# A change to a kernel

A Trainium2 kernel in raw Bass. Each change is traced through the code before it is run; then its result is given, and at the end why.

## The inputs

From the reference program:

~~~python
kernel_name = 'mk_xattn_ffn_d1_seqx_r2_2a8f8b'
~~~

The reference program's inputs, by name, type and shape:

~~~text
x: float32 [32, 256, 512]
ctx_1024: float32 [32, 256, 512]
mask_SxS2_bk0: bool [256, 256]
L0_xattn_wq: float32 [512, 512]
L0_xattn_bq: float32 [512]
L0_xattn_wk: float32 [512, 512]
L0_xattn_bk: float32 [512]
L0_xattn_wv: float32 [512, 512]
L0_xattn_bv: float32 [512]
L0_xattn_wo: float32 [512, 512]
L0_xattn_bo: float32 [512]
L0_ffn_w_gate: float32 [512, 8]
L0_ffn_c_fc: float32 [8, 512, 1536]
L0_ffn_c_proj: float32 [8, 768, 512]
~~~

## The kernel

This version passes the check below. Parts that the changes do not touch are left out, as marked.

~~~python
import concourse.bass as bass
from concourse import mybir
F32 = mybir.dt.float32
F32R = mybir.dt.float32r
BF16 = mybir.dt.bfloat16
I32 = mybir.dt.int32
U32 = mybir.dt.uint32
U8 = mybir.dt.uint8
ALU = mybir.AluOpType
ACT = mybir.ActivationFunctionType
X_AXIS = mybir.AxisListType.X
P = 128
BATCH, SEQ, D = 32, 256, 512
HEADS, DK = 16, 32
TILES = SEQ // P
DC = D // P
HPC = P // DK
TOKENS = BATCH * SEQ
EXPERTS, TOP_K, CAPACITY = 8, 2, 2048
DFF = 3 * D
GATE = DFF // 2
MC = GATE // P
SLOTS = CAPACITY // P
CHUNK = 512
CT = CHUNK // P
CHUNKS = CAPACITY // CHUNK
PIECE = 2
PIECES = MC // PIECE
LN_EPS = 1e-5
MASKED = 1e9
OVER = float(1 << 20)
SCALE = float(DK) ** -0.5
LAG = 3
PASSES = ((0, 0), (0, 1), (1, 0))
HALVES = 2
STACKED = 16 * len(PASSES) * HPC
W_ORDER = (1, 0, 2, 3)
def need(eng, sem, value):
    if isinstance(value, int) and value <= 0:
        return
    eng.wait_ge(sem, value)
def is_step(n, number):
    return isinstance(n, int) and n == number
def settle(eng):
    eng.nop(nofuse=True)
def attention_block(nc, x, ctx_t, mask, w_attn, b_qk, b_v, b_o, w_gate, out, xn2_rows, table):
    from contextlib import ExitStack
    x_rows = x.rearrange("(b t p) d -> b p t d", t=TILES, p=P)
    out_rows = out[0:TOKENS, :].rearrange("(b t p) d -> b p t d", t=TILES, p=P)
    xn2_out = xn2_rows[0:TOKENS, :].rearrange("(b t p) d -> b p t d", t=TILES, p=P)
    with ExitStack() as stack:
        def sb(name, shape, dt=F32):
            return stack.enter_context(nc.sbuf_tensor(name, shape, dt))
        def ps(name, shape):
            return stack.enter_context(nc.psum_tensor(name, shape, F32))
        def sem(name):
            return stack.enter_context(nc.semaphore(name))
        w_hi = sb("w_hi", [P, 4, DC, D], F32R)
        w_lo = sb("w_lo", [P, 4, DC, D], F32R)
        w_parts = (w_hi, w_lo)
        wg = sb("wg", [P, DC, EXPERTS])
        bias_qk = sb("bias_qk", [P, 2, DC])
        bias_v = sb("bias_v", [P, D])
        bias_o = sb("bias_o", [P, D])
        mask_u8 = sb("mask_u8", [P, TILES, SEQ], U8)
        mask_add = sb("mask_add", [P, TILES, SEQ])
        row_any = sb("row_any", [P, TILES])
        ident = sb("ident", [P, P])
        before = sb("before", [P, P], BF16)
        ones = sb("ones", [P, P], BF16)
        expert_ids = sb("expert_ids", [P, EXPERTS])
        list_base = sb("list_base", [P, TILES, EXPERTS])
        half_pow = sb("half_pow", [P, TILES])
        tok_ids = sb("tok_ids", [P, TILES])
        default_rec = sb("default_rec", [P, SLOTS, 2], I32)
        xin = sb("xin", [P, 2, TILES, D])
        xn = sb("xn", [P, TILES, D])
        xt = [sb("xt_hi", [P, DC, SEQ], F32R), sb("xt_lo", [P, DC, SEQ], F32R)]
        x_bo = sb("x_bo", [P, TILES, D])
        zeros = x_bo[:, 0, :]
        cin = sb("cin", [P, DC, SEQ])
        ct = [sb("ct_hi", [P, 2, DC, SEQ], F32R), sb("ct_lo", [P, 2, DC, SEQ], F32R)]
        qk = [sb("qk_hi", [P, 2, DC, SEQ], F32R), sb("qk_lo", [P, 2, DC, SEQ], F32R)]
        stacks = [sb(f"{name}_stack", [len(PASSES) * DK, DC, HPC, SEQ], F32R) for name in "qk"]
        v = sb("v", [P, 2, TILES, D])
        scores_sb = sb("scores_sb", [P, 4, TILES, SEQ])
        neg_scores = scores_sb[:, 0:2]
        probs_t = scores_sb[:, 2:4]
        probs = sb("probs", [P, 4, TILES, SEQ])
        low = sb("low", [P, 4, TILES])
        row_sum = sb("row_sum", [P, 4, TILES])
        row_inv = sb("row_inv", [P, 4, TILES])
        at = [sb("at_hi", [P, DC, SEQ], F32R), sb("at_lo", [P, DC, SEQ], F32R)]
        x2_xn2 = sb("x2_xn2", [P, 2, TILES, D])
        x2, xn2 = x2_xn2[:, 0], x2_xn2[:, 1]
        x2t = x2.rearrange("p t (c i) -> p (t c) i", i=SEQ)
        w_raw = [a.rearrange("p a t (c i) -> p (a t c) i", i=i).rearrange("p (c j) i -> p c (j i)", j=D // i)
                 for a, i in ((x2_xn2, D), (probs, SEQ), (v, D), (scores_sb, SEQ))]
        stats = sb("stats", [P, 2, TILES, 6])
        moments = sb("moments", [P, 2, TILES, 2])
        shifted = sb("shifted", [P, 2, TILES])
        rstd = sb("rstd", [P, 2, TILES])
        logits = sb("logits", [P, TILES, EXPERTS])
        top = sb("top", [P, TILES, 8])
        top_at = sb("top_at", [P, TILES, 8], U32)
        top_id = sb("top_id", [P, TILES, TOP_K])
        chosen = sb("chosen", [P, TILES, TOP_K, EXPERTS])
        member = sb("member", [P, TILES, EXPERTS], BF16)
        members_before = sb("members_before", [P, EXPERTS], BF16)
        fall = sb("fall", [P, TILES, 8])
        weight_exp = sb("weight_exp", [P, TILES, 8])
        weight_sum = sb("weight_sum", [P, TILES])
        weight_inv = sb("weight_inv", [P, TILES])
        over = sb("over", [P, TILES, EXPERTS])
        place = sb("place", [P, TILES, EXPERTS])
        place_k = sb("place_k", [P, TILES, TOP_K, EXPERTS])
        place_f = sb("place_f", [P, TILES, TOP_K])
        place_i = sb("place_i", [P, TILES, TOP_K], I32)
        rec = sb("rec", [P, TILES, TOP_K, 2], I32)
        scores_ps = [ps(f"scores_ps{i}", [P, TILES, SEQ]) for i in range(2)]
        probs_t_ps = [ps(f"probs_t_ps{i}", [P, TILES, SEQ]) for i in range(2)]
        attn_ps = [ps(f"attn_ps{i}", [P, 512]) for i in range(2)]
        bank_a = ps("bank_a", [P, 512])
        bank_b = ps("bank_b", [P, 512])
        setup_loaded = sem("setup_loaded")
# ... lines 126 to 153 left out
        masked = sem("masked")
        exped = sem("exped")
        inverted = sem("inverted")
        normed = sem("normed")
        turned = sem("turned")
        turned_copied = sem("turned_copied")
        attended = sem("attended")
        at_hi_done = sem("at_hi_done")
        at_split = sem("at_split")
        wo_full = sem("wo_full")
        x2_ready = sem("x2_ready")
# ... lines 165 to 184 left out
        def steps(eng, step):
            for n in range(-2, LOOPED):
                step(n, n % 2)
            with eng.Fori(LOOPED // 2, (BATCH - 3) // 2) as j:
                step(j * 2 + 1, 1, inner=True)
                step(j * 2 + 2, 0, inner=True)
            for n in range(BATCH - 3, BATCH + 1):
                step(n, n % 2)
        X, Y = 0, 1
        QK_AT = {1: (1, 0, Y), 2: (1, 1, X), 7: (0, 0, X), 9: (0, 1, Y)}
        WEIGHTS_AT = {5: 2, 6: 3}
        LOOPED = 3
        def bank_of(role, p):
            return (bank_a, bank_b)[(role + p) % 2]
        def has(n, inner, ahead):
            return inner or 0 <= n + ahead < BATCH
        def load_c(eng, n):
            need(eng, ct_split, n * DC)
            settle(eng)
            eng.dma_start(cin[:, :, :], ctx_t[n]).then_inc(c_loaded, 16)
        def load_x(eng, n, p):
            need(eng, xn_ready, n - 1)
            need(eng, xbo_ready, (n - 1) * TILES)
            settle(eng)
            eng.dma_start(xin[:, p, :, :], x_rows[n]).then_inc(x_loaded[p], 16)
        with nc.Block() as block:
            @block.sync
            def _(sp):
                def load_w(i):
                    sp.dma_start(w_raw[i], w_attn[W_ORDER[i]]).then_inc(w_loaded[i], 16)
                def stack_heads(which, n, half):
                    chunks = slice(half * DC // HALVES, (half + 1) * DC // HALVES)
                    need(sp, scored, (n - 1) * HEADS + (half + 1) * HEADS // HALVES)
                    settle(sp)
                    sp.wait_ge((q_ready, k_ready)[which], n * DC + (half + 1) * DC // HALVES)
                    for r in range(HPC):
                        for i, parts in enumerate(PASSES):
                            source = qk[parts[which]][r * DK:(r + 1) * DK, which, chunks, :]
                            sp.dma_start(stacks[which][i * DK:(i + 1) * DK, chunks, r, :].bitcast(F32),
                                         source.bitcast(F32)).then_inc(stacked[which][half], 16)
                def step(n, p, inner=False):
                    if is_step(n, -2):
# ... lines 227 to 241 left out
                        sp.dma_start(xn2_rows[TOKENS:TOKENS + P, :], zeros).then_inc(defaults_stored, 16)
                        return
                    if has(n, inner, 0):
                        stack_heads(1, n, 1)
# ... lines 246 to 254 left out
            def _(pool):
# ... lines 256 to 274 left out
                def records(count, i):
                    t, k = divmod(i, TOP_K)
                    pool.wait_ge(rec_ready, count)
                    settle(pool)
                    nc.gpsimd.indirect_dma_start(
                        out=table[:, :],
                        out_offset=bass.IndirectOffsetOnAxis(ap=place_i[:, t, k:k + 1].bitcast(U32), axis=0),
                        in_=rec[:, t, k, :], in_offset=None, bounds_check=EXPERTS * CAPACITY - 1,
                        oob_is_err=False).then_inc(rec_stored, 16)
                def root(which, count, var_done, shift_done, rstd_done):
                    pool.wait_ge(var_done, count)
                    settle(pool)
                    nc.gpsimd.tensor_scalar(shifted[:, which, :], moments[:, which, :, 1], LN_EPS, 0.0,
                                            ALU.add, ALU.add).then_inc(shift_done, 1)
                    pool.wait_ge(shift_done, count)
                    nc.gpsimd.tensor_tensor(rstd[:, which, :], shifted[:, which, :], half_pow[:, :],
                                            ALU.pow).then_inc(rstd_done, 1)
                def step(n, p, inner=False):
                    q = 1 - p
                    for s in range(HEADS):
                        g = n * HEADS + s
                        if (s == 0 and has(n, inner, -1)) or (s > 0 and has(n, inner, 0)):
                            r = (s - 1) % 4
                            pool.wait_ge(inverted, g)
                            settle(pool)
                            for t in range(TILES):
                                last = nc.gpsimd.tensor_scalar(probs[:, r, t, :], probs[:, r, t, :],
                                                               row_inv[:, r, t:t + 1], 1.0, ALU.mult, ALU.mult)
                            last.then_inc(normed, 1)
# ... lines 304 to 318 left out
                        if s in (6, 8) and has(n, inner, 0):
# ... lines 320 to 326 left out
                            nc.gpsimd.tensor_tensor(x_bo[:, t, :], xin[:, p, t, :], bias_o[:, :],
                                                    ALU.add).then_inc(xbo_ready, 1)
                        if s == (8 if is_step(n, -2) else 13) and has(n, inner, 2):
                            root(0, n + 3, ln1_var, ln1_shift, ln1_rstd)
                        if s < TILES * TOP_K and has(n, inner, -2):
# ... lines 332 to 335 left out
                for i in range(TILES * TOP_K):
                    records(BATCH, i)
                pool.wait_ge(rec_stored, 16 * TILES * TOP_K * BATCH)
            @block.scalar
            def _(act):
                def step(n, p, inner=False):
                    q = 1 - p
                    heads = has(n, inner, 0)
                    proj = has(n, inner, 1)
                    tail = has(n, inner, -1)
                    def weights_hi(i):
                        m = W_ORDER[i]
                        act.wait_ge(w_loaded[i], 16)
                        nc.scalar.activation(w_hi[:, m, :, :], w_raw[i], ACT.Copy,
                                             scale=1.0 if m else -SCALE).then_inc(w_hi_done, 1)
                    if is_step(n, -2):
                        weights_hi(0)
                        weights_hi(1)
                    def attn_hi(group, slot):
                        act.wait_ge(attended, group * HPC + HPC)
                        if slot == 0:
                            need(act, wo_full, n * TILES)
                        nc.scalar.copy(at[0][:, slot, :], attn_ps[slot % 2][:, 0:SEQ]).then_inc(at_hi_done, 1)
                    for s in range(HEADS):
                        g = n * HEADS + s
                        if tail if s < LAG else heads:
                            act.wait_ge(turned, g - LAG + 1)
                            need(act, attended, g - LAG - 1)
                            r = (s - LAG) % 2
                            nc.scalar.copy(probs_t[:, r], probs_t_ps[r][:, :, :]).then_inc(turned_copied, 1)
                        if s == 14 and tail:
                            act.wait_ge(fall_ready, n)
                            nc.scalar.activation(weight_exp[:, :, :], fall[:, :, :], ACT.Exp).then_inc(weight_exped, 1)
                        if heads:
                            act.wait_ge(masked, g + 1)
                            need(act, turned, g - 3)
                            for t in range(TILES):
                                last = nc.scalar.activation(probs[:, s % 4, t, :], neg_scores[:, s % 2, t, :],
                                                            ACT.Exp, scale=-1.0, bias=low[:, s % 4, t:t + 1],
                                                            accum_out=row_sum[:, s % 4, t:t + 1])
                            last.then_inc(exped, 1)
                        if s in (0, 3) and proj:
                            t = s // 3
                            if t == 0:
                                need(act, q_full, (n + 1) * 2)
                            act.wait_ge(xt_full, (n + 1) * TILES + t + 1)
                            nc.scalar.copy(xt[0][:, :, t * P:(t + 1) * P], bank_of((X, Y)[t], p)[:, :].rearrange(
                                "p (c i) -> p c i", c=DC)).then_inc(xt_hi_done, 1)
                        if s in QK_AT and proj:
                            which, half, role = QK_AT[s]
                            act.wait_ge((q_full, k_full)[which], (n + 1) * 2 + half + 1)
                            need(act, stacked[which][half], (n + 1) * STACKED)
                            if is_step(n, -1):
                                act.wait_ge(dve_const, 4)
                                act.wait_ge(setup_loaded, 80)
                            for i in range(2):
                                m = half * 2 + i
                                nc.scalar.activation(qk[0][:, which, m, :],
                                                     bank_of(role, p)[:, i * SEQ:(i + 1) * SEQ], ACT.Identity,
                                                     bias=bias_qk[:, which, m:m + 1]).then_inc(qk_hi_done[which], 1)
                        if is_step(n, -1) and s in WEIGHTS_AT:
                            weights_hi(WEIGHTS_AT[s])
                        if s == LAG and tail:
                            attn_hi(n * DC - 1, DC - 1)
                        if s > LAG and (s - LAG) % HPC == 0 and heads:
                            attn_hi(n * DC + (s - LAG) // HPC - 1, (s - LAG) // HPC - 1)
                        if s in (9, 11) and tail:
                            t = (s - 9) // 2
                            act.wait_ge(x2_stored, n * 16)
                            act.wait_ge(x2t_full, n * TILES - TILES + t + 1)
                            nc.scalar.copy(x2t[:, :, t * P:(t + 1) * P], bank_of(X, p)[:, :].rearrange(
                                "p (c i) -> p c i", c=DC)).then_inc(x2t_ready, 1)
                        if s == 14 and has(n, inner, 3):
                            load_c(act, n + 3)
                        if s == 6 and tail:
                            act.wait_ge(x2_ready, n * TILES)
                            settle(act)
                            act.dma_start(out_rows[n - 1], x2).then_inc(x2_stored, 16)
                        if s == 12 and tail:
                            act.wait_ge(xn2_ready, n)
                            settle(act)
# ... lines 417 to 421 left out
            def _(dve):
                nc.vector.memset(ones[:, :], 1.0).then_inc(dve_const, 1)
                nc.vector.memset(members_before[:, :], 0.0).then_inc(dve_const, 1)
                ROUTE = 16
                LN = 4
                def moments_of(which, chain, base, source, var_done):
                    for t in range(TILES):
                        nc.vector.bn_stats(stats[:, which, t, :], source[:, t, :]).then_inc(chain, 1)
                    dve.wait_ge(chain, base + TILES)
                    settle(dve)
                    for t in range(TILES):
                        last = nc.vector.bn_aggr(moments[:, which, t, :], stats[:, which, t, :])
                    last.then_inc(var_done, 1)
                def normalise(which, source, dst, done):
                    for t in range(TILES):
                        last = nc.vector.tensor_scalar(dst[:, t, :], source[:, t, :], moments[:, which, t, 0:1],
                                                       rstd[:, which, t:t + 1], ALU.subtract, ALU.mult)
                    last.then_inc(done, 1)
                def step(n, p, inner=False):
                    q = 1 - p
                    heads = has(n, inner, 0)
                    proj = has(n, inner, 1)
                    tail = has(n, inner, -1)
                    def split_w(i):
                        m = W_ORDER[i]
                        dve.wait_ge(w_hi_done, i + 1)
                        nc.vector.scalar_tensor_tensor(w_lo[:, m, :, :], w_raw[i], 1.0 if m else -SCALE,
                                                       w_hi[:, m, :, :].bitcast(F32), ALU.mult,
                                                       ALU.subtract).then_inc(w_split, 1)
                    def v_out(t):
                        dve.wait_ge(v_full, (n + 1) * TILES + t + 1)
                        if t == 0:
                            need(dve, attended, n * HEADS)
                        nc.vector.tensor_tensor(v[:, q, t, :], bank_of(Y, p)[:, :], bias_v[:, :],
                                                ALU.add).then_inc(v_ready, 1)
                    def attn_lo(group, slot):
                        dve.wait_ge(at_hi_done, group + 1)
                        nc.vector.tensor_tensor(at[1][:, slot, :], attn_ps[slot % 2][:, 0:SEQ],
                                                at[0][:, slot, :].bitcast(F32), ALU.subtract).then_inc(at_split, 1)
                    for s in range(HEADS):
                        g = n * HEADS + s
                        if heads:
                            dve.wait_ge(scored, g + 1)
                            need(dve, exped, g - 1)
                            settle(dve)
                            for t in range(TILES):
                                last = nc.vector.tensor_tensor_reduce(
                                    out=neg_scores[:, s % 2, t, :], in0=scores_ps[s % 2][:, t, :],
                                    in1=mask_add[:, t, :], scale=row_any[:, t:t + 1], scalar=3e38,
                                    op0=ALU.add, op1=ALU.min, accum_out=low[:, s % 4, t:t + 1])
                            last.then_inc(masked, 1)
                        if (s == 0 and tail) or (s > 0 and heads):
                            r = (s - 1) % 4
                            dve.wait_ge(exped, g)
                            need(dve, normed, g - 4)
                            nc.vector.reciprocal(row_inv[:, r, :], row_sum[:, r, :]).then_inc(inverted, 1)
                        if s in (1, 4) and proj:
                            t = s // 3
                            dve.wait_ge(xt_hi_done, (n + 1) * TILES + t + 1)
                            nc.vector.tensor_tensor(xt[1][:, :, t * P:(t + 1) * P],
                                                    bank_of((X, Y)[t], p)[:, :].rearrange("p (c i) -> p c i", c=DC),
                                                    xt[0][:, :, t * P:(t + 1) * P].bitcast(F32),
                                                    ALU.subtract).then_inc(xt_split, 1)
                        if s - 1 in QK_AT and proj:
                            which, half, role = QK_AT[s - 1]
                            dve.wait_ge(qk_hi_done[which], (n + 1) * DC + half * 2 + 2)
                            for i in range(2):
                                m = half * 2 + i
                                nc.vector.scalar_tensor_tensor(
                                    qk[1][:, which, m, :], bank_of(role, p)[:, i * SEQ:(i + 1) * SEQ],
                                    bias_qk[:, which, m:m + 1], qk[0][:, which, m, :].bitcast(F32), ALU.add,
                                    ALU.subtract).then_inc((q_ready, k_ready)[which], 1)
                        if s == 0 and tail:
                            attn_lo(n * DC - 2, DC - 2)
                        if is_step(n, -1) and s in WEIGHTS_AT:
                            split_w(WEIGHTS_AT[s])
                        if s == LAG and tail:
                            attn_lo(n * DC - 1, DC - 1)
                        if s > LAG + 1 and (s - LAG) % HPC == 1 and heads:
                            attn_lo(n * DC + (s - LAG) // HPC - 1, (s - LAG) // HPC - 1)
                        if s in (4, 5) and tail:
                            t = s - 4
                            dve.wait_ge(wo_full, n * TILES - TILES + t + 1)
# ... lines 505 to 507 left out
                            nc.vector.tensor_tensor(x2[:, t, :], bank_of((X, Y)[t], p)[:, :], x_bo[:, t, :],
                                                    ALU.add).then_inc(x2_ready, 1)
                        if s == 6 and tail:
                            dve.wait_ge(x2_ready, n * TILES)
                            settle(dve)
                            need(dve, xn2_ready, n - 1)
                            moments_of(1, ln2_step, (n - 1) * TILES, x2, ln2_var)
                        if s == 8 and tail:
                            dve.wait_ge(ln2_rstd, n)
                            need(dve, xn2_stored, (n - 1) * 16)
# ... lines 518 to 521 left out
                        if s == 12 and has(n, inner, 2):
# ... lines 523 to 525 left out
                            moments_of(0, ln1_step, (n + 2) * TILES, xin[:, p], ln1_var)
                        if s == 13 and tail:
                            base = (n - 1) * ROUTE
                            dve.wait_ge(logits_full, n)
# ... lines 530 to 556 left out
                            nc.vector.tensor_tensor(member[:, :, :], chosen[:, :, 0, :], chosen[:, :, 1, :],
                                                    ALU.add).then_inc(member_ready, 1)
                        if s == 14 and tail:
                            base = (n - 1) * ROUTE + 7
                            dve.wait_ge(weight_exped, n)
# ... lines 562 to 571 left out
                            dve.wait_ge(route_step, base + 4)
                            nc.vector.tensor_scalar(tok_ids[:, :], tok_ids[:, :], float(SEQ), None,
                                                    ALU.add).then_inc(route_step, 1)
                        if s == 14 and has(n, inner, 2):
# ... lines 576 to 578 left out
                        if s == 15 and proj:
                            v_out(1)
                        if s == 15 and tail:
                            base = (n - 1) * ROUTE + 12
                            dve.wait_ge(place_full, n)
# ... lines 584 to 620 left out
                steps(dve, step)
            @block.tensor
            def _(pe):
                pe.wait_ge(pool_const, 11)
                def transposed(bank, source, t, done):
                    for c in range(DC):
                        last = nc.tensor.transpose(bank[:, c * P:(c + 1) * P], source[:, t, c * P:(c + 1) * P],
                                                   ident[:, :])
                    last.then_inc(done, 1)
                def columns(bank, i, m, matrix, rhs):
                    first = True
                    for c in range(DC):
                        for a, b in PASSES:
                            last = nc.tensor.matmul(bank[:, i * SEQ:(i + 1) * SEQ],
                                                    w_parts[a][:, matrix, c, m * P:(m + 1) * P], rhs[b][:, c, :],
                                                    start=first, stop=(c == DC - 1 and (a, b) == PASSES[-1]))
                            first = False
                    return last
                def rows(bank, matrix, lhs, t, done, chunks=range(DC), split=None, base=0):
                    first = chunks[0] == 0
                    for c in chunks:
                        if split is not None:
                            pe.wait_ge(split, base + c + 1)
                        for a, b in PASSES:
                            last = nc.tensor.matmul(bank[:, :], lhs[a][:, c, t * P:(t + 1) * P],
                                                    w_parts[b][:, matrix, c, :],
                                                    start=first, stop=(c == DC - 1 and (a, b) == PASSES[-1]))
                            first = False
                    if chunks[-1] == DC - 1:
                        last.then_inc(done, 1)
                def step(n, p, inner=False):
                    q = 1 - p
                    heads = has(n, inner, 0)
                    proj = has(n, inner, 1)
                    tail = has(n, inner, -1)
                    xt_rhs = [part[:, :, :] for part in xt]
                    ct_rhs = [part[:, q, :, :] for part in ct]
                    for s in range(HEADS):
                        g = n * HEADS + s
                        if heads:
                            if s % (HEADS // HALVES) == 0:
                                for which in range(2):
                                    pe.wait_ge(stacked[which][s * HALVES // HEADS], (n + 1) * STACKED)
                            need(pe, masked, g - 1)
                            for t in range(TILES):
                                last = nc.tensor.matmul(scores_ps[s % 2][:, t, :],
                                                        stacks[0][:, s // HPC, s % HPC, t * P:(t + 1) * P],
                                                        stacks[1][:, s // HPC, s % HPC, :], start=True, stop=True)
                            last.then_inc(scored, 1)
                        if tail if s < LAG else heads:
                            pe.wait_ge(normed, g - LAG + 1)
                            h = (s - LAG) % HEADS
                            for u in range(TILES):
                                for t in range(TILES):
                                    last = nc.tensor.transpose(probs_t_ps[h % 2][:, u, t * P:(t + 1) * P],
                                                               probs[:, h % 4, t, u * P:(u + 1) * P],
                                                               ident[:, :])
                            last.then_inc(turned, 1)
                        if tail if s <= LAG else heads:
                            h = (s - LAG - 1) % HEADS
                            par, of = (p, n) if s > LAG else (q, n - 1)
                            c, r = h // HPC, (h % HPC) * DK
                            pe.wait_ge(turned_copied, g - LAG)
                            if h % HPC == 0:
                                need(pe, at_split, of * DC + c - 1)
                            if h == 0:
                                pe.wait_ge(v_ready, of * TILES + TILES)
                            for u in range(TILES):
                                last = nc.tensor.matmul(attn_ps[c % 2][r:r + DK, 0:SEQ],
                                                        v[:, par, u, h * DK:(h + 1) * DK],
                                                        probs_t[:, h % 2, u, :],
                                                        start=(u == 0), stop=(u == TILES - 1))
                            last.then_inc(attended, 1)
                        if s == 0 and proj:
                            pe.wait_ge(xn_ready, n + 2)
                            need(pe, v_ready, (n + 1) * TILES)
                            transposed(bank_of(X, p), xn, 0, xt_full)
                        if s == 1 and proj:
                            if is_step(n, -1):
                                pe.wait_ge(w_split, 1)
                            pe.wait_ge(ct_split, (n + 2) * DC)
                            need(pe, q_ready, (n + 1) * DC)
                            need(pe, place_used, n - 1)
                            for i in range(2):
                                last = columns(bank_of(Y, p), i, i, 1, ct_rhs)
                            last.then_inc(k_full, 1)
                        if s == 2 and proj:
                            pe.wait_ge(xt_split, (n + 1) * TILES + 1)
                            for i in range(2):
                                last = columns(bank_of(X, p), i, 2 + i, 1, ct_rhs)
                            last.then_inc(k_full, 1)
                        if s == 3 and proj:
                            pe.wait_ge(k_ready, (n + 1) * DC + 2)
                            transposed(bank_of(Y, p), xn, 1, xt_full)
                        if s == 4 and tail:
                            if is_step(n, 1):
                                pe.wait_ge(w_split, 4)
                            if proj:
                                pe.wait_ge(k_ready, (n + 1) * DC + DC)
                            else:
                                pe.wait_ge(v_ready, BATCH * TILES)
                                need(pe, x2_ready, (n - 1) * TILES)
                            rows(bank_of(X, p), 3, at, 0, wo_full, split=at_split, base=(n - 1) * DC)
                        if s == 5 and tail:
                            if proj:
                                pe.wait_ge(xt_split, (n + 1) * TILES + 2)
                            else:
                                pe.wait_ge(place_used, n - 1)
                            rows(bank_of(Y, p), 3, at, 1, wo_full)
                        if s in (6, 7, 8, 9) and proj:
# ... lines 731 to 735 left out
                            if m % 2 == 0:
                                if tail:
                                    pe.wait_ge(x2_ready, (n - 1) * TILES + m // 2 + 1)
                                elif m == 0:
                                    pe.wait_ge(k_ready, (n + 1) * DC + DC)
                            last = columns(bank_of((X, Y)[m // 2], p), m % 2, m, 0, xt_rhs)
                            if m % 2:
                                last.then_inc(q_full, 1)
                        if s == 9 and tail:
                            pe.wait_ge(xn2_ready, n)
                            if proj:
                                pe.wait_ge(q_ready, (n + 1) * DC + 2)
                            else:
                                pe.wait_ge(x2_ready, (n - 1) * TILES + 1)
                            transposed(bank_of(X, p), xn2, 0, x2t_full)
                        if s == 11 and tail:
                            pe.wait_ge(x2t_ready, (n - 1) * TILES + 1)
                            transposed(bank_of(X, p), xn2, 1, x2t_full)
                        if s == 13 and tail:
                            if is_step(n, 1):
                                pe.wait_ge(setup_loaded, 80)
                                pe.wait_ge(dve_const, 6)
                            pe.wait_ge(x2t_ready, n * TILES)
                            for t in range(TILES):
                                for c in range(DC):
                                    last = nc.tensor.matmul(bank_of(X, p)[:, t * EXPERTS:(t + 1) * EXPERTS],
                                                            x2t[:, c, t * P:(t + 1) * P], wg[:, c, :],
                                                            start=(c == 0), stop=(c == DC - 1))
                            last.then_inc(logits_full, 1)
                        if s in (11, 13, 14) and proj:
# ... lines 766 to 769 left out
                            if s == 13:
                                pe.wait_ge(v_ready, (n + 1) * TILES + 1)
                            rows(bank_of(Y, p), 2, [part[:, q] for part in ct], 0 if s == 11 else 1, v_full,
                                 {11: range(DC), 13: range(DC // 2), 14: range(DC // 2, DC)}[s])
                        if s == 15 and tail:
                            pe.wait_ge(member_ready, n)
                            for t in range(TILES):
                                terms = [(before, member[:, t, :]), (ones, members_before[:, :])]
                                terms += [(ones, member[:, u, :]) for u in range(t)]
                                for i, (a, b) in enumerate(terms):
                                    last = nc.tensor.matmul(bank_of(X, p)[:, t * EXPERTS:(t + 1) * EXPERTS], a[:, :],
                                                            b, start=(i == 0), stop=(i == len(terms) - 1))
                            last.then_inc(place_full, 1)
                steps(pe, step)
def expert_block(nc, c_fc, c_proj, out, xn2_rows, table):
    from contextlib import ExitStack
    with ExitStack() as stack:
        def sb(name, shape, dt=F32):
            return stack.enter_context(nc.sbuf_tensor(name, shape, dt))
        def ps(name, shape):
            return stack.enter_context(nc.psum_tensor(name, shape, F32))
        def sem(name):
            return stack.enter_context(nc.semaphore(name))
# ... lines 793 to 820 left out
        gathered = [sem(f"gathered{i}") for i in range(2)]
        turned = sem("turned2")
        xt_hi_done = sem("xe_hi_done")
        xt_split = sem("xe_split")
# ... lines 825 to 832 left out
        def experts(eng, expert):
            expert(0, False)
            with eng.Fori(1, EXPERTS - 1) as e:
                expert(e, False)
            expert(EXPERTS - 1, True)
        with nc.Block() as block:
# ... lines 839 to 842 left out
                def load_fc(e, j):
                    cols = slice(j * PIECE * P, (j + 1) * PIECE * P)
                    sp.dma_start(fc_raw[:, :, cols], c_fc[e].rearrange(
                        "p c (h i) -> p (c h) i", h=2)[:, :, cols]).then_inc(fc_loaded[j], 16)
# ... lines 847 to 865 left out
            def _(pool):
# ... lines 867 to 871 left out
                def gather(q, i):
                    par = i % 2
                    need(pool, turned, (q - 1) * DC)
                    settle(pool)
                    for t in range(CT):
                        nc.gpsimd.indirect_dma_start(
                            out=xg[:, par, t, :], out_offset=None, in_=xn2_rows[:, :],
                            in_offset=bass.IndirectOffsetOnAxis(
                                ap=gather_ids[:, i * CT + t, 0:1].bitcast(U32), axis=0)).then_inc(gathered[par], 16)
                nc.gpsimd.tensor_copy(gather_ids[:, :, :], lists[:, 0, :, :]).then_inc(ids_ready, 1)
                pool.wait_ge(ids_ready, 1)
                gather(0, 0)
                def expert(e, final):
                    for i in range(CHUNKS):
                        q = e * CHUNKS + i
                        ahead = i < CHUNKS - 1 or not final
                        if i == CHUNKS - 1 and ahead:
                            for par in range(2):
                                pool.wait_ge(gathered[par], e * (8 * CT * CHUNKS) + 8 * CT * CHUNKS)
                            settle(pool)
                            nc.gpsimd.tensor_copy(gather_ids[:, :, :], lists[:, e + 1, :, :]).then_inc(ids_ready, 1)
# ... lines 893 to 915 left out
            def _(act):
                def fc_hi(e, m):
                    act.wait_ge(fc_loaded[m // PIECE], e * 16 + 16)
                    need(act, up_done, e * (CHUNKS * MC) + (m + 1 - MC))
                    cols = slice(m * P, (m + 1) * P)
                    nc.scalar.copy(fc[0][:, :, cols], fc_raw[:, :, cols]).then_inc(fc_hi_done, 1)
                def pj_hi(e, k):
                    act.wait_ge(pj_loaded, e * 16 + 16)
                    need(act, down_done, e * SLOTS)
                    nc.scalar.copy(pj[0][:, k, :], pj_raw[:, k, :]).then_inc(pj_hi_done, 1)
                def turn(q, par, c):
                    need(act, up_done, (q - 1) * MC)
                    act.wait_ge(turned, q * DC + c + 1)
                    nc.scalar.copy(xt[0][:, par, c, :], turn_ps[c % 2][:, :]).then_inc(xt_hi_done, 1)
                fc_hi(0, 0)
                for c in range(DC):
# ... lines 932 to 934 left out
                def expert(e, final):
                    for i in range(CHUNKS):
                        q = e * CHUNKS + i
                        for m in range(MC):
# ... lines 939 to 947 left out
                            need(act, down_done, q * CT)
                            nc.scalar.copy(ht[0][:, m, :], hidden[:, m % 2, :]).then_inc(ht_hi_done, 1)
                        for t in range(CT):
                            if i == CHUNKS - 1 and not final and t < MC // 2:
# ... lines 952 to 960 left out
            def _(dve):
                def low(dst, source, hi, done):
                    nc.vector.tensor_tensor(dst, source, hi.bitcast(F32), ALU.subtract).then_inc(done, 1)
                def fc_lo(e, m):
                    dve.wait_ge(fc_hi_done, e * MC + m + 1)
                    cols = slice(m * P, (m + 1) * P)
                    low(fc[1][:, :, cols], fc_raw[:, :, cols], fc[0][:, :, cols], fc_split)
                def turn(q, par, c):
                    dve.wait_ge(xt_hi_done, q * DC + c + 1)
                    low(xt[1][:, par, c, :], turn_ps[c % 2][:, :], xt[0][:, par, c, :], xt_split)
                fc_lo(0, 0)
                for c in range(DC):
# ... lines 973 to 994 left out
            def _(pe):
                pe.wait_ge(ident_ready, 2)
                def turn(q, e, i, c):
                    if c == 0:
                        pe.wait_ge(gathered[i % 2], e * (8 * CT * CHUNKS) + 16 * CT * (i // 2 + 1))
                    need(pe, xt_split, q * DC + c - 1)
                    for t in range(CT):
                        last = nc.tensor.transpose(turn_ps[c % 2][:, t * P:(t + 1) * P],
                                                   xg[:, i % 2, t, c * P:(c + 1) * P], ident[:, :])
                    last.then_inc(turned, 1)
                for c in range(DC):
                    turn(0, 0, 0, c)
# ... lines 1007 to 1043 left out
def build(nc, x, ctx_t, mask, w_attn, b_qk, b_v, b_o, w_gate, c_fc, c_proj, out):
    xn2_rows = nc.dram_tensor("xn2_rows", [TOKENS + P, D], F32, kind="Internal").ap()
    table = nc.dram_tensor("table", [EXPERTS * CAPACITY, 2], I32, kind="Internal").ap()
    attention_block(nc, x, ctx_t, mask, w_attn, b_qk, b_v, b_o, w_gate, out, xn2_rows, table)
    expert_block(nc, c_fc, c_proj, out, xn2_rows, table)
def kernel(**inputs):
# ... lines 1050 to 1052 left out
    def rows_to_partitions(a, chunks):
        a = a.reshape(a.shape[:-2] + (chunks, P, a.shape[-1]))
        return np.ascontiguousarray(np.swapaxes(a, -3, -2))
# ... lines 1056 to 1071 left out
    args = [nc.dram_tensor(f"in_{n}", a.shape, mybir.dt.from_np(a.dtype), kind="ExternalInput").ap()
            for n, a in arrays.items()]
    out = nc.dram_tensor("out", [TOKENS + P, D], F32, kind="ExternalOutput").ap()
# ... lines 1075 to 1078 left out
~~~

## The check

Each version is built for the chip and then run in the instruction-level simulator with its race detector on. The run must end, and the outputs must be finite and agree with the reference within bounds. A version can fail by a data race, a semaphore race, a deadlock, NaN or inf, wrong values, a read of memory that it has not written, or a refusal by the build. The simulator fills memory that was never written with NaN and refuses most reads of bytes that still belong to an earlier tile. The race detector takes semaphore waits and drains, with what follows from them, as order. Queue order serves between TensorE's matmuls and transposes, except in the row-tile case below; on another engine it does not order a compute instruction's write after an earlier compute instruction's read, whatever the distance. It also counts as data races, when nothing orders them, two engines on one PSUM bank and 32-partition quadrant, reads included; two matmuls from different row tiles of one tiling mode into one bank and quadrant; and two Pool instructions in which different Q7 cores both read or both write the same 16 partitions, the cores being counted from each operand's start partition. A wait on an engine's compute instruction covers its earlier compute instructions. Most reads of SBUF or PSUM bytes last written under another tensor's name are refused, padding included.

## Change 1, to the kernel above

~~~diff
--- before.py
+++ after.py
@@ -35,6 +35,10 @@
 HALVES = 2
 STACKED = 16 * len(PASSES) * HPC
 W_ORDER = (1, 0, 2, 3)
+TURNED = 5
+def turned_slot(head):
+    group, r = divmod(head % HEADS, HPC)
+    return r + HPC if group % 2 and r < TURNED - HPC else r
 def need(eng, sem, value):
     if isinstance(value, int) and value <= 0:
         return
@@ -83,9 +87,7 @@
         qk = [sb("qk_hi", [P, 2, DC, SEQ], F32R), sb("qk_lo", [P, 2, DC, SEQ], F32R)]
         stacks = [sb(f"{name}_stack", [len(PASSES) * DK, DC, HPC, SEQ], F32R) for name in "qk"]
         v = sb("v", [P, 2, TILES, D])
-        scores_sb = sb("scores_sb", [P, 4, TILES, SEQ])
-        neg_scores = scores_sb[:, 0:2]
-        probs_t = scores_sb[:, 2:4]
+        probs_t = sb("probs_t", [P, TURNED, TILES, SEQ])
         probs = sb("probs", [P, 4, TILES, SEQ])
         low = sb("low", [P, 4, TILES])
         row_sum = sb("row_sum", [P, 4, TILES])
@@ -95,7 +97,7 @@
         x2, xn2 = x2_xn2[:, 0], x2_xn2[:, 1]
         x2t = x2.rearrange("p t (c i) -> p (t c) i", i=SEQ)
         w_raw = [a.rearrange("p a t (c i) -> p (a t c) i", i=i).rearrange("p (c j) i -> p c (j i)", j=D // i)
-                 for a, i in ((x2_xn2, D), (probs, SEQ), (v, D), (scores_sb, SEQ))]
+                 for a, i in ((x2_xn2, D), (probs, SEQ), (v, D), (probs_t[:, 0:4], SEQ))]
         stats = sb("stats", [P, 2, TILES, 6])
         moments = sb("moments", [P, 2, TILES, 2])
         shifted = sb("shifted", [P, 2, TILES])
@@ -360,17 +362,17 @@
                         g = n * HEADS + s
                         if tail if s < LAG else heads:
                             act.wait_ge(turned, g - LAG + 1)
-                            need(act, attended, g - LAG - 1)
-                            r = (s - LAG) % 2
-                            nc.scalar.copy(probs_t[:, r], probs_t_ps[r][:, :, :]).then_inc(turned_copied, 1)
+                            h = (s - LAG) % HEADS
+                            back = h % HPC + (HPC if h % HPC < TURNED - HPC else 0)
+                            need(act, attended, g - LAG - back)
+                            nc.scalar.copy(probs_t[:, turned_slot(h)], probs_t_ps[h % 2][:, :, :]).then_inc(turned_copied, 1)
                         if s == 14 and tail:
                             act.wait_ge(fall_ready, n)
                             nc.scalar.activation(weight_exp[:, :, :], fall[:, :, :], ACT.Exp).then_inc(weight_exped, 1)
                         if heads:
                             act.wait_ge(masked, g + 1)
-                            need(act, turned, g - 3)
                             for t in range(TILES):
-                                last = nc.scalar.activation(probs[:, s % 4, t, :], neg_scores[:, s % 2, t, :],
+                                last = nc.scalar.activation(probs[:, s % 4, t, :], probs[:, s % 4, t, :],
                                                             ACT.Exp, scale=-1.0, bias=low[:, s % 4, t:t + 1],
                                                             accum_out=row_sum[:, s % 4, t:t + 1])
                             last.then_inc(exped, 1)
@@ -462,11 +464,11 @@
                         g = n * HEADS + s
                         if heads:
                             dve.wait_ge(scored, g + 1)
-                            need(dve, exped, g - 1)
+                            need(dve, turned, g - 3)
                             settle(dve)
                             for t in range(TILES):
                                 last = nc.vector.tensor_tensor_reduce(
-                                    out=neg_scores[:, s % 2, t, :], in0=scores_ps[s % 2][:, t, :],
+                                    out=probs[:, s % 4, t, :], in0=scores_ps[s % 2][:, t, :],
                                     in1=mask_add[:, t, :], scale=row_any[:, t:t + 1], scalar=3e38,
                                     op0=ALU.add, op1=ALU.min, accum_out=low[:, s % 4, t:t + 1])
                             last.then_inc(masked, 1)
@@ -669,6 +671,7 @@
                             last.then_inc(scored, 1)
                         if tail if s < LAG else heads:
                             pe.wait_ge(normed, g - LAG + 1)
+                            need(pe, turned_copied, g - LAG - 1)
                             h = (s - LAG) % HEADS
                             for u in range(TILES):
                                 for t in range(TILES):
@@ -676,21 +679,21 @@
                                                                probs[:, h % 4, t, u * P:(u + 1) * P],
                                                                ident[:, :])
                             last.then_inc(turned, 1)
-                        if tail if s <= LAG else heads:
-                            h = (s - LAG - 1) % HEADS
+                        if (s - LAG) % HPC == 0 and (tail if s <= LAG else heads):
+                            c = ((s - LAG) // HPC - 1) % DC
                             par, of = (p, n) if s > LAG else (q, n - 1)
-                            c, r = h // HPC, (h % HPC) * DK
                             pe.wait_ge(turned_copied, g - LAG)
-                            if h % HPC == 0:
-                                need(pe, at_split, of * DC + c - 1)
-                            if h == 0:
+                            need(pe, at_split, of * DC + c - 1)
+                            if c == 0:
                                 pe.wait_ge(v_ready, of * TILES + TILES)
                             for u in range(TILES):
-                                last = nc.tensor.matmul(attn_ps[c % 2][r:r + DK, 0:SEQ],
-                                                        v[:, par, u, h * DK:(h + 1) * DK],
-                                                        probs_t[:, h % 2, u, :],
-                                                        start=(u == 0), stop=(u == TILES - 1))
-                            last.then_inc(attended, 1)
+                                for h in range(c * HPC, (c + 1) * HPC):
+                                    r = (h % HPC) * DK
+                                    last = nc.tensor.matmul(attn_ps[c % 2][r:r + DK, 0:SEQ],
+                                                            v[:, par, u, h * DK:(h + 1) * DK],
+                                                            probs_t[:, turned_slot(h), u, :],
+                                                            start=(u == 0), stop=(u == TILES - 1))
+                            last.then_inc(attended, HPC)
                         if s == 0 and proj:
                             pe.wait_ge(xn_ready, n + 2)
                             need(pe, v_ready, (n + 1) * TILES)
~~~

### Trace

1. Hunks in order.
 - Constants: `TURNED = 5` and `turned_slot(head)`.
 - SBUF: `scores_sb` (4 slots) goes and `probs_t` becomes its own tensor of 5 slots. `neg_scores` disappears.
 - `w_raw[3]` now views `probs_t[:, 0:4]`.
 - ScalarE: the copy targets `turned_slot(h)`, with a new `attended` threshold. The exp runs in place in `probs[:, s % 4]` and loses its `turned` wait.
 - VectorE: the masked scores go to `probs[:, s % 4]`; the wait on `exped` becomes one on `turned, g - 3`.
 - TensorE: a new `turned_copied` wait before the transposes; the value matmuls are issued once per group of four heads, with `attended` raised by `HPC`.

2. Slots by hand. HPC is 4, so TURNED - HPC is 1. Heads 0..3 take slots 0,1,2,3; heads 4..7 take 4,1,2,3; heads 8..11 take 0,1,2,3; heads 12..15 take 4,1,2,3. Sixteen heads are an even number of groups, so the next image starts at slot 0 again without a break.

3. Can a copy overwrite a slot still being read? Write G = g - LAG.
 - r = 0: `back` is 0 + 4. The last user of the slot is G-8, whose group is G-8..G-5, complete at `attended` = G-4. The wait is exactly G-4.
 - r = 1, 2, 3: `back` is r, so the wait is the group's first head, G - r, which means that every earlier group is complete. The last user G-4 is in the previous group.
 
 Every threshold is a multiple of 4, as are the increments. Closed by `need(act, attended, g - LAG - back)`.

4. Group matmuls. They run at s = 3, 7, 11, 15, giving c = 3 (image n-1), 0, 1, 2. At s = 7 the wait is `turned_copied` >= 16n+4, so heads 0..3 are copied. At s = 3 it is 16n, so heads 12..15 of image n-1 are. Parity: for s = 3, `par, of = (q, n - 1)`. `at_split` must reach of*4+c-1, that is, group c-2 is split, the last user of `attn_ps[c % 2]`; the split in turn waits on `at_hi_done`, so both readers are finished. In the old code the last head of each group was also served at s = 3, 7, 11, 15, so `attn_hi`, `attn_lo` and `v_out` meet the same completion points.

5. Accumulation order is now u outside, h inside: four groups are open in one bank. Does a `start` clear a neighbour? Each output is 32 partitions at r = 0, 32, 64, 96, a different quadrant. The Trainium skill's PSUM page says that groups in different quadrants of one bank are independent. All four contract over 128 partitions, so no differing row tiles arise.

6. `last.then_inc(attended, HPC)` sits on the final matmul, h = 4c+3, u = 1. Matmuls complete in program order, so it covers the other three heads. The skill's overview gives 1 as the compute increment; whether 4 is refused is not settled by it, but `then_inc` takes an amount. This stays a small residue.

7. PSUM for transposes: `probs_t_ps[G % 2]` was last filled for G-2. The new wait, `turned_copied` >= G-1, counts heads up to G-2. Without it the thinner matmul waits would have left this open; the line closes it. The first trip, n = 0, s = 3, gives -1 and is skipped.

8. `probs` as score scratch. VectorE writes slot s % 4 for head g; its last user is g-4. `turned` >= g-3 means that head is transposed, and TensorE had waited for `normed`, which follows `inverted`, `exped` and `masked` of that head. So Pool, ScalarE and TensorE are all done with it. ScalarE then waits `masked, g + 1`, which carries the removed `turned` wait along, so `row_sum[s % 4]` is safe too: its reciprocal for g-4 precedes on that chain.

9. What else did `need(dve, exped, g - 1)` protect? `low[:, s % 4]` is read by exp of g-4; the chain in step 8 gives `exped` >= g-3, enough. `neg_scores` no longer exists. `scores_ps[s % 2]` is guarded by `masked, g - 1` on TensorE. The exp in place reads and writes the same address element by element.

10. Aliased weights. `w_raw[1]` lies in `probs`, now first written by VectorE at n = 0, s = 0. Is that ordered after VectorE's own `split_w(1)` read, since queue order would not count? That call is left out, as are lines 731 to 735. VectorE's `scored` wait follows from `stacked`, which follows `q_ready` raised by VectorE at n = -1, s = 8; an increment covers earlier VectorE work, including late-weight splits at s = 5 and 6. Query columns need matrix 0, `W_ORDER[1]`, so its split belongs before that.
 `w_raw[3]` lies in slots 0..3 of `probs_t`, first copied into at n = 0, s = 3, after `turned` and hence `masked`, which VectorE raised after `split_w(3)` at n = -1, s = 6. That split waited for ScalarE's read. The view of 4 x 2 x 256 is contiguous and gives 4 x 512.

11. Deadlock. VectorE at step s now needs TensorE's transposes of step s-1, so TensorE may wait, before those, only on VectorE up to s-1. Later waits inside step s-1 may not need VectorE step s either: it begins with `dve.wait_ge(scored, g + 1)`, which TensorE meets only at its own step s.
 Checked: s = 2 needs `xt_split` from VectorE 1; s = 3 needs `k_ready` from 2; s = 4 needs `at_split` from 3; s = 5 needs 4; s = 9 needs `q_ready` from 8; s = 15 needs `member_ready` from 13; the next s = 0 needs `v_ready` from 15.
 ScalarE's copy for r = 1 at s = 8 needs group 0, issued at s = 7. TensorE at s = 7 needs the copy of head 3, made at s = 6. At s = 3, head 0's transposes do not depend on group 3. No cycle appears in the printed lines.

12. Last trip, n = 32: copies and transposes run for s = 0..2, the group c = 3 at s = 3; the count ends at 512. The loop body uses only static s and h in `turned_slot`.

13. Space grows by 2 KiB. Sum per partition: weights 65536; constants through `default_rec` 8088 more (73624); `xin`, `xn`, `xt`, `x_bo`, `cin` to 102296; `ct`, `qk` to 135064; `stacks` to 167832; `v` to 176024; `probs_t` 10240 to 186264; `probs` to 194456; three small ones to 194552; `at` and `x2_xn2` to 210936; the rest 1008, giving 211944. Rounding small tensors to 32 bytes adds about 216: 212160. The usable size is about 212,800 (the skill's about 208 KiB). It fits with about 650 bytes.

14. Weighing: no fault was found. The riskiest new access is the VectorE write into `probs[:, s % 4]`, closed by `need(dve, turned, g - 3)`. The residues are the tight space and the increment by 4. The forecast is that the version passes.

Verdict before the run: it passes the check (chance of passing: 86 in 100).

### Result

The version passed the check. It also gave the right result on a Trainium2 chip.

## Why change 1 passed

A near version failed with a data race:

~~~text
PsumBankConflict: PSUM bank conflict (core 0): PE WRITE(probs_t_ps0) and the earlier Activation READ(probs_t_ps0) both use PSUM bank 2, partitions 0-31, and nothing orders them: the earlier instruction is Activation instruction #29 and engine PE is only synchronized with Activation instructions through #26.
Prior Instruction I-1738 : ACT TensorCopy wait:S[turned]>=1 out=[dt.float32@probs_t_set:[[2560, 128], [1, 512]]] in=[dt.float32@probs_t_ps0_set:[[512, 128], [1, 512]]]  update:S[turned_copied]++1
[cut]
~~~

From that version to this one:

~~~diff
--- before.py
+++ after.py
@@ -672,4 +672,5 @@
                         if tail if s < LAG else heads:
                             pe.wait_ge(normed, g - LAG + 1)
+                            need(pe, turned_copied, g - LAG - 1)
                             h = (s - LAG) % HEADS
                             for u in range(TILES):
~~~

The easiest place to break was reuse of the two transpose banks, `probs_t_ps[h % 2]`. In the passing kernel the value matmul of every head came after `pe.wait_ge(turned_copied, g - LAG)`, so before the transposes of head G = g - LAG TensorE had already waited, one step earlier, for G - 1 copies. That covers head G - 2, the last user of the bank.

Grouping the value matmuls under `(s - LAG) % HPC == 0` leaves that wait only at s = 3, 7, 11 and 15. The added `need(pe, turned_copied, g - LAG - 1)` restores the threshold G - 1 exactly.

The near version differs by this line alone. Its message names a ScalarE read of `probs_t_ps0` that waits `turned` >= 1, so the copy of head 0. The PE write is likely the transposes of head 2 at n = 0, s = 5; there the line asks for `turned_copied` >= 1. The rule comes from the message, and the Trainium skill's PSUM page agrees: two engines on one bank and quadrant, with nothing ordering them, collide.

Score scratch in `probs` is held by `need(dve, turned, g - 3)`, and the five slots of `probs_t` by the `attended` threshold with `back`.

The trace in hindsight. Step 7 decided it: it derived G - 1 and head G - 2, and said that without the line the bank would be open, which the near version's message confirms. The recount of step 13 agrees: 211944 bytes, 212160 after rounding, about 650 below the usable size of about 212,800; the build's acceptance settles the space. The result also settles the doubt in step 6 about raising `attended` by 4, and shows no cycle for step 11. Step 10 rested partly on left-out lines, the call `split_w(1)` and the query columns; the check found no race there.

To carry over. When per-head matmuls are merged into one group per several heads, check which other instruction relied on the waits that came with each of them: here the transposes into a two-bank PSUM ring needed the `turned_copied` wait again at every head.
